# A change to a kernel

A Trainium2 kernel in Tile for eight cores. Each change is traced through the code before it is run; then its result is given, and at the end why.

## The inputs

From the reference program:

~~~python
kernel_name = 'mk_seq_preln_d1_jaxref_r4_29c9e0'
_drawn_inputs = setup_float32
def setup_float32(seed: int=0):
    np.random.seed(seed)
    _w = jnp.asarray
    def _L0_attn_setup():
        import jax, jax.numpy as jnp
        import numpy as np
        NUM_HEADS = 16
        def _l2_normalize_complex(z):
            n = jnp.sqrt(jnp.sum(jnp.abs(z) ** 2, axis=-1, keepdims=True))
            return z / n
        key = jax.random.key(0)
        k1, k2, k3, k4 = jax.random.split(key, 4)
        B, S, D = (4, 1024, 512)
        scale = 1.0 / np.sqrt(D)
        return {'x': jax.random.normal(k1, (B, S, D), dtype=jnp.float32), 'W_q': jax.random.normal(k2, (D, D), dtype=jnp.float32) * scale, 'W_kv': jax.random.normal(k3, (D, D), dtype=jnp.float32) * scale, 'W_o': jax.random.normal(k4, (D, D), dtype=jnp.float32) * scale}
    _L0_attn_in = _L0_attn_setup()
    def _L0_ffn_setup():
        import jax, jax.numpy as jnp
        import numpy as np
        B, S, H, I = (1, 64, 512, 1536)
        def _quantized_matmul(x, w, scale):
            wq = w.astype(jnp.float8_e4m3fn).astype(x.dtype)
            y = jnp.einsum('bsi,io->bso', x, wq)
            return y * scale
        key = jax.random.key(0)
        ks = jax.random.split(key, 7)
        return {'x': jax.random.normal(ks[0], (B, S, H), dtype=jnp.float32), 'gate_w': jax.random.normal(ks[1], (H, I), dtype=jnp.float32) * 0.02, 'up_w': jax.random.normal(ks[2], (H, I), dtype=jnp.float32) * 0.02, 'down_w': jax.random.normal(ks[3], (I, H), dtype=jnp.float32) * 0.02, 'gate_scale': jax.random.uniform(ks[4], (I,), dtype=jnp.float32, minval=0.5, maxval=1.5), 'up_scale': jax.random.uniform(ks[5], (I,), dtype=jnp.float32, minval=0.5, maxval=1.5), 'down_scale': jax.random.uniform(ks[6], (H,), dtype=jnp.float32, minval=0.5, maxval=1.5)}
    _L0_ffn_in = _L0_ffn_setup()
    _d = {'L0_attn_x': _L0_attn_in['x'], 'L0_attn_W_q': _L0_attn_in['W_q'], 'L0_attn_W_kv': _L0_attn_in['W_kv'], 'L0_attn_W_o': _L0_attn_in['W_o'], 'L0_ffn_gate_w': _L0_ffn_in['gate_w'], 'L0_ffn_up_w': _L0_ffn_in['up_w'], 'L0_ffn_down_w': _L0_ffn_in['down_w'], 'L0_ffn_gate_scale': _L0_ffn_in['gate_scale'], 'L0_ffn_up_scale': _L0_ffn_in['up_scale'], 'L0_ffn_down_scale': _L0_ffn_in['down_scale']}
    _x0 = _d['L0_attn_x']
    _d['L0_attn_x'] = jax.random.normal(jax.random.fold_in(jax.random.key(0), 1), (4, 512, 512), dtype=_x0.dtype)
    del _x0
    return _d
def setup_float32(seed=0):
    import zlib
    import numpy as np
    out = dict(_drawn_inputs(seed))
    spreads = {}
    factors = {}
    for name, (base, spread) in spreads.items():
        noise = np.random.default_rng([zlib.crc32(name.encode()), seed]).standard_normal(out[name].shape)
        drawn = base * np.exp(spread * noise) if base else spread * noise
        out[name] = jnp.asarray(drawn.astype(out[name].dtype))
    for name, factor in factors.items():
        out[name] = (out[name] * factor).astype(out[name].dtype)
    return out
def setup_inputs():
    return {k: jnp.asarray(v).astype(jnp.bfloat16) for k, v in setup_float32(0).items()}
~~~

## The kernel

This version passes the check below.

~~~python
import numpy as np
from concourse import mybir
from concourse.libnrt import (
    PhysicalAddress,
    get_dma_mask_from_physical,
    logical_to_physical_core_id,
)
BF = mybir.dt.bfloat16
F32 = mybir.dt.float32
U16 = mybir.dt.uint16
I32 = mybir.dt.int32
ACTF = mybir.ActivationFunctionType
ALU = mybir.AluOpType
AB = ("core_a", "core_b")
ALL = ("core_a", "core_b", "hbm")
def input_shard_spec():
    return {
        "L0_attn_x": (AB, "hbm", None),
        "L0_attn_W_q": (ALL, None),
        "L0_attn_W_o": (ALL, None),
        "L0_ffn_gate_w": ("hbm", AB),
        "L0_ffn_up_w": ("hbm", AB),
        "L0_ffn_down_w": (AB, "hbm"),
        "L0_ffn_down_scale": ("hbm",),
    }
def _bf16(a):
    import ml_dtypes
    return np.ascontiguousarray(a.astype(ml_dtypes.bfloat16))
def _constants():
    n = np.arange(32)
    re = np.zeros((32, 16))
    im = np.zeros((32, 16))
    g_rr = np.zeros((16, 32))
    g_ii = np.zeros((16, 32))
    g_x = np.zeros((16, 32))
    alt = (-1.0) ** n
    re[:, 0] = 1 / np.sqrt(32)
    im[:, 0] = alt / np.sqrt(32)
    g_rr[0] = 1 / 32
    g_ii[0] = alt / 32
    for j in range(1, 16):
        c = np.cos(2 * np.pi * j * n / 32)
        s = np.sin(2 * np.pi * j * n / 32)
        re[:, j] = np.sqrt(2 / 32) * c
        im[:, j] = -np.sqrt(2 / 32) * s
        g_rr[j] = c / 32
        g_ii[j] = -c / 32
        g_x[j] = -s / 32
    fwd = np.zeros((128, 128))
    for h in range(4):
        for r, m in enumerate((re, im)):
            fwd[h * 32 : h * 32 + 32, r * 64 + h * 16 : r * 64 + h * 16 + 16] = m
    inv = np.zeros((128, 3, 128))
    for h in range(4):
        for half in range(2):
            r = slice(half * 64 + h * 16, half * 64 + h * 16 + 16)
            for t, g in enumerate((g_rr, g_ii, g_x)):
                inv[r, t, h * 32 : h * 32 + 32] = g
    ones = np.kron(np.eye(8), np.ones((16, 16)))
    return _bf16(np.concatenate([np.eye(128), fwd, ones, inv.reshape(128, 384)], axis=1))
def _phys(arm, rank):
    lg = arm.logical - arm.logical % 8 + rank
    return logical_to_physical_core_id(lg, arm.node_id_4 & 1, trn_type="TRN2")
def _mask(arm, src, dst):
    return get_dma_mask_from_physical(_phys(arm, src), _phys(arm, dst))
def _send(cc, arm, dst, out_ap, in_ap, sem):
    pa = PhysicalAddress.from_phys(_phys(arm, dst), node_id=arm.node_id_4)
    cc.remote_dma(
        out_ap,
        in_ap,
        remote_sem=sem,
        pid=pa.pnc,
        routing_id=pa.rid,
        dma_engine_mask=_mask(arm, arm.logical % 8, dst),
    )
def kernel(tc, ins, outs):
    nc = tc.nc
    x_d, wq_d, wkv_d, wo_d = (ins["L0_attn_" + k] for k in ("x", "W_q", "W_kv", "W_o"))
    gw_d, uw_d, dw_d = (ins["L0_ffn_" + k] for k in ("gate_w", "up_w", "down_w"))
    gs_d, us_d, ds_d = (ins["L0_ffn_" + k] for k in ("gate_scale", "up_scale", "down_scale"))
    out = outs[0]
    const_d = nc.inline_tensor(_constants(), name="const_tab")
    ET = mybir.EngineType
    with (
        tc.sbuf_pool(name="w", bufs=1) as wp,
        tc.sbuf_pool(name="work", bufs=2) as sp,
        tc.psum_pool(name="pt", bufs=2) as pt,
        tc.psum_pool(name="pa", bufs=4) as pa,
        tc.psum_pool(name="po", bufs=1) as po,
        tc.manual_schedule(engines={ET.PE, ET.Activation, ET.DVE, ET.SP, ET.Pool}),
    ):
        qall, oall = (wp.tile([128, 8, 256], BF, name=n) for n in ("qall", "oall"))
        gall = [wp.tile([128, 8, 256], BF, name=f"gall{j}") for j in range(3)]
        uall = [wp.tile([128, 8, 256], BF, name=f"uall{j}") for j in range(3)]
        dall = wp.tile([128, 8, 768], BF, name="dall")
        carry = wp.tile([128, 4], F32, name="carry")
        yall = [wp.tile([128, 8, w], BF, name=f"yall{i}") for i, w in enumerate((512, 256, 256))]
        x_sb = wp.tile([128, 2, 512], BF, name="x_sb")
        const = wp.tile([128, 768], BF, name="const")
        raw = {k: wp.tile([128, 768], BF, name="raw_" + k) for k in "gud"}
        wraw = {k: wp.tile([64, 512], BF, name="w_" + k) for k in ("q", "o")}
        wkv_sb = wp.tile([128, 4, 512], BF, name="wkv_sb")
        dsc = wp.tile([128, 256], BF, name="dsc")
        scl = wp.tile([24, 128], BF, name="scl")
        ident, fwd, ones = const[:, 0:128], const[:, 128:256], const[:, 256:384]
        inv = const[:, 384:768].rearrange("p (t n) -> p t n", t=3)
        nc.sync.dma_start(out=x_sb[:, 0, :], in_=x_d[0, 0:128, :])
        nc.scalar.dma_start(out=const[:, 0:256], in_=const_d[:, 0:256])
        nc.sync.dma_start(out=x_sb[:, 1, :], in_=x_d[0, 128:256, :])
        nc.gpsimd.dma_start(out=wraw["q"][:], in_=wq_d[:, :])
        nc.scalar.dma_start(out=wkv_sb[:], in_=wkv_d[:, :].rearrange("(c p) d -> p c d", p=128))
        nc.gpsimd.dma_start(out=wraw["o"][:], in_=wo_d[:, :])
        nc.sync.dma_start(out=raw["g"][:].rearrange("p (k i) -> p k i", k=2), in_=gw_d[:, :].rearrange("(k p) i -> p k i", p=128))
        nc.scalar.preload_act_table_set("natural_log_exp_and_others")
        warm = wp.tile([128, 512], BF, name="warm")
        zero = wp.tile([128, 4], F32, name="zero")
        eps = wp.tile([128, 1], F32, name="eps")
        nc.vector.memset(warm[:], 0.0)
        nc.vector.memset(zero[:], 0.0)
        nc.vector.memset(eps[:], 1e-5)
        def warmup(n, pool=po, tag="o1"):
            ps = pool.tile([128, 512], F32, tag=tag, name="warm_ps")
            for k in range(n):
                nc.tensor.matmul(ps[:], lhsT=warm[:, 0:128], rhs=warm[:], start=k == 0, stop=k == n - 1)
        warmup(6)
        cc_cm = tc.collective(
            replica_groups=[list(range(8))],
            shared_outs=[qall[:], oall[:], dall[:], carry[:], *(t[:] for t in (*gall, *uall, *yall))],
            sems=14,
        )
        with cc_cm as cc:
            def gather(dst, src, i):
                inc = cc.remote_dma_broadcast_einops(
                    dst, src, remote_sem=cc.sems[i], repeat="R p f -> S p R f"
                )
                cc.wait_inc(cc.sems[i], inc, acquire=[dst])
            st = wp.tile([128, 2, 6], F32, name="st1")
            mv = wp.tile([128, 2, 2], F32, name="mv1")
            rs = wp.tile([128, 2], F32, name="rs1")
            xn = wp.tile([128, 2, 512], BF, name="xn1")
            xnT = wp.tile([128, 4, 256], BF, name="xnT")
            def stats(i):
                nc.vector.bn_stats(out=st[:, i, :], in_=x_sb[:, i, :])
                nc.vector.bn_aggr(out=mv[:, i, :], in_=st[:, i, :])
                nc.scalar.activation(out=rs[:, i : i + 1], in_=mv[:, i, 1:2], func=ACTF.Ln, bias=eps[:])
                nc.scalar.activation(out=rs[:, i : i + 1], in_=rs[:, i : i + 1], func=ACTF.Exp, scale=-0.5)
            def apply(i):
                nc.vector.tensor_scalar(
                    out=xn[:, i, :], in0=x_sb[:, i, :], scalar1=mv[:, i, 0:1], scalar2=rs[:, i : i + 1],
                    op0=ALU.subtract, op1=ALU.mult,
                )
                ps = pt.tile([128, 4, 128], BF, tag="tp", name="tp")
                for k in range(4):
                    nc.tensor.transpose(ps[:, k, :], xn[:, i, k * 128 : (k + 1) * 128], ident)
                return ps
            wsh = {k: wp.tile([128, 256], BF, name="wsh_" + k) for k in wraw}
            def prep(k, tag, evac):
                if k == "o":
                    ps = po.tile([128, 4, 64], BF, tag=tag, name="ps_wo")
                    for m in range(4):
                        nc.tensor.transpose(ps[:, m, :], wraw[k][:, m * 128 : (m + 1) * 128], ident[0:64, 0:64])
                else:
                    ps = po.tile([128, 4, 64], F32, tag=tag, name="ps_w")
                    for m in range(4):
                        nc.tensor.matmul(
                            ps[:, m, :].rearrange("p (r f) -> p r f", r=2),
                            lhsT=wraw[k][:, m * 128 : (m + 1) * 128],
                            rhs=fwd[0:64, :].rearrange("p (r f) -> p r f", r=2)[:, :, 0:32],
                            start=True,
                            stop=True,
                        )
                evac(out=wsh[k][:], in_=ps[:].rearrange("p a b -> p (a b)"))
            wkvT = wp.tile([128, 4, 512], BF, name="wkvT")
            def prep_kv(m, evac):
                ps = pa.tile([128, 2, 2, 2, 64], F32, tag="acc", name="ps_w")
                for c in range(4):
                    nc.tensor.matmul(
                        ps[:, c // 2, :, c % 2, :],
                        lhsT=wkv_sb[:, c, m * 128 : (m + 1) * 128],
                        rhs=fwd.rearrange("p (r f) -> p r f", r=2),
                        start=True,
                        stop=True,
                    )
                evac(out=wkvT[:, m, :], in_=ps[:].rearrange("p a b c d -> p (a b c d)"))
            stats(0)
            prep("q", "o0", nc.scalar.copy)
            gather(qall[:], wsh["q"][:], 1)
            nc.gpsimd.dma_start(out=const[:, 256:768], in_=const_d[:, 256:768])
            nc.gpsimd.dma_start(out=raw["u"][:].rearrange("p (k i) -> p k i", k=2), in_=uw_d[:, :].rearrange("(k p) i -> p k i", p=128))
            nc.gpsimd.dma_start(out=raw["d"][:].rearrange("p (j n) -> p j n", j=3), in_=dw_d[:, :].rearrange("(j p) n -> p j n", p=128))
            nc.gpsimd.dma_start(out=dsc[:], in_=ds_d[:].unsqueeze(0).to_broadcast([128, 256]))
            nc.gpsimd.dma_start(out=scl[0:12, :], in_=gs_d[:].rearrange("(c p) -> c p", p=128))
            nc.gpsimd.dma_start(out=scl[12:24, :], in_=us_d[:].rearrange("(c p) -> c p", p=128))
            warmup(1)
            nc.vector.bn_stats(out=st[:, 1, :], in_=x_sb[:, 1, :])
            t0 = apply(0)
            nc.vector.bn_aggr(out=mv[:, 1, :], in_=st[:, 1, :])
            nc.scalar.activation(out=rs[:, 1:2], in_=mv[:, 1, 1:2], func=ACTF.Ln, bias=eps[:])
            nc.scalar.activation(out=rs[:, 1:2], in_=rs[:, 1:2], func=ACTF.Exp, scale=-0.5)
            nc.vector.tensor_copy(out=xnT[:, :, 0:128], in_=t0[:])
            prep_kv(0, nc.scalar.copy)
            prep_kv(1, nc.scalar.copy)
            t1 = apply(1)
            prep_kv(2, nc.vector.tensor_copy)
            nc.scalar.copy(out=xnT[:, :, 128:256], in_=t1[:])
            prep_kv(3, nc.vector.tensor_copy)
            prep("o", "o0", nc.scalar.copy)
            gather(oall[:], wsh["o"][:], 2)
            warmup(3)
            qt = {k: [wp.tile([128, 768], BF, name=n + k) for n in ("ex_", "mg_", "t_", "q_")] for k in "gud"}
            def quantize(k, step):
                ex, mg, t, q = qt[k]
                eng = nc.vector if k == "g" else nc.gpsimd
                if step == 0:
                    nc.vector.tensor_scalar(
                        out=ex[:].bitcast(U16), in0=raw[k][:].bitcast(U16), scalar1=0x7F80, scalar2=None, op0=ALU.bitwise_and
                    )
                elif step == 1:
                    nc.vector.tensor_scalar(
                        out=mg[:], in0=ex[:], scalar1=2.0**-6, scalar2=24.0, op0=ALU.max, op1=ALU.mult
                    )
                elif step == 2:
                    eng.tensor_tensor(out=t[:], in0=raw[k][:], in1=mg[:], op=ALU.add)
                elif step == 3:
                    o, a, b = q[:], t[:], mg[:]
                    if k != "d":
                        o = o.rearrange("p (j k i) -> p j k i", j=3, k=2)
                        a, b = (v.rearrange("p (k j i) -> p j k i", j=3, k=2) for v in (a, b))
                    eng.tensor_tensor(out=o, in0=a, in1=b, op=ALU.subtract)
                else:
                    q3 = q[:].rearrange("p (j n) -> p j n", j=3)
                    eng.tensor_tensor(
                        out=q3, in0=q3, in1=dsc[:].unsqueeze(1).to_broadcast([128, 3, 256]), op=ALU.mult
                    )
            def gather_gu(which, j):
                dst, k, sem = (gall, "g", 4) if which == 0 else (uall, "u", 7)
                gather(dst[j][:], qt[k][3][:, j * 256 : (j + 1) * 256], sem + j)
            wqT = wp.tile([128, 2, 8, 128], BF, name="wqT")
            def repack(g):
                nc.vector.tensor_copy(
                    out=wqT[:, g, :, :].rearrange("p a (r f) -> p a r f", r=4),
                    in_=qall[:, 4 * g : 4 * g + 4, :].rearrange("p r (a f) -> p a r f", a=8),
                )
            def project(kind, g):
                ps = pa.tile([128, 2, 256], F32, tag="acc", name="ps")
                for r in range(2):
                    for k in range(4):
                        f0 = g * 256 + r * 128
                        lhsT = wkvT[:, k, f0 : f0 + 128] if kind == "kv" else wqT[:, g, 2 * k + r, :]
                        nc.tensor.matmul(ps[:, r, :], lhsT=lhsT, rhs=xnT[:, k, :], start=k == 0, stop=k == 3)
                sq = sp.tile([128, 2, 256], BF, tag="sq", name="sq")
                nc.scalar.activation(out=sq[:], in_=ps[:], func=ACTF.Square)
                return ps, sq
            def norms(sq):
                pn = pt.tile([128, 256], F32, tag="tp", name="pn")
                for r in range(2):
                    nc.tensor.matmul(pn[:], lhsT=ones, rhs=sq[:, r, :], start=r == 0, stop=r == 1)
                ln = sp.tile([128, 256], F32, tag="ln", name="ln")
                rn = sp.tile([128, 256], F32, tag="rn", name="rn")
                nc.scalar.activation(out=ln[:], in_=pn[:], func=ACTF.Ln)
                nc.scalar.activation(out=rn[:], in_=ln[:], func=ACTF.Exp, scale=-0.5)
                return rn
            tot = wp.tile([128, 4], F32, name="tot")
            kn = [wp.tile([128, 2, 256], BF, name=f"kn{g}") for g in range(2)]
            cs = {(g, i): wp.tile([128, 2, 128], BF, name=f"cs{g}{i}") for g in range(2) for i in range(2)}
            qn = [wp.tile([128, 2, 256], BF, name=f"qn{g}") for g in range(2)]
            def keys(g, kv):
                rn = norms(kv[1])
                for r in range(2):
                    nc.vector.scalar_tensor_tensor(
                        out=kn[g][:, r, :], in0=kv[0][:, r, :], scalar=1.0, in1=rn[:],
                        op0=ALU.mult, op1=ALU.mult, accum_out=tot[:, 2 * g + r : 2 * g + r + 1],
                    )
            def queries(g, qp):
                rn = norms(qp[1])
                nc.vector.tensor_tensor(
                    out=qn[g][:], in0=qp[0][:], in1=rn[:].unsqueeze(1).to_broadcast([128, 2, 256]), op=ALU.mult
                )
            def scan(g, i):
                for r in range(2):
                    n = kn[g][:, r, i * 128 : (i + 1) * 128]
                    nc.vector.tensor_tensor_scan(
                        out=cs[g, i][:, r, :], data0=n, data1=n,
                        initial=cs[g, 0][:, r, 127:128] if i else 0.0, op0=ALU.add, op1=ALU.bypass,
                    )
            for step in range(2):
                for k in "ug":
                    quantize(k, step)
            repack(0)
            repack(1)
            quantize("u", 2)
            quantize("u", 3)
            kv0 = project("kv", 0)
            kv1 = project("kv", 1)
            quantize("g", 2)
            quantize("g", 3)
            gather_gu(0, 0)
            keys(0, kv0)
            q0 = project("q", 0)
            keys(1, kv1)
            q1 = project("q", 1)
            for arm in tc.SwitchCoreId([ET.Pool]):
                r = arm.logical % 8
                if r % 2 == 0:
                    _send(cc, arm, r + 1, carry[:], tot[:], cc.sems[3])
                    _send(cc, arm, r, carry[:], zero[:], cc.sems[3])
                m = _mask(arm, r - r % 2, r)
                cc.wait_inc(cc.sems[3], bin(m).count("1"), acquire=[carry[:]])
            gather_gu(1, 0)
            gather_gu(0, 1)
            scan(0, 0)
            scan(1, 0)
            quantize("d", 0)
            quantize("d", 1)
            quantize("d", 2)
            gather_gu(1, 1)
            quantize("d", 3)
            gather_gu(0, 2)
            quantize("d", 4)
            gather_gu(1, 2)
            gather(dall[:], qt["d"][3][:], 10)
            queries(0, q0)
            queries(1, q1)
            pss = pt.tile([128, 24], BF, tag="tp", name="pss")
            nc.tensor.transpose(pss[:], scl[:], ident[0:24, 0:24])
            scT = wp.tile([128, 24], F32, name="scT")
            nc.scalar.copy(out=scT[:], in_=pss[:])
            warmup(6)
            vT = [wp.tile([128, 2, 2, 128], BF, name=f"vT{i}") for i in range(2)]
            x1 = [wp.tile([128, 512], F32, name=f"x1_{i}") for i in range(2)]
            xn2T = [wp.tile([128, 4, 128], BF, name=f"xn2T{i}") for i in range(2)]
            wos, prods, vps = [None, None], {}, [None, None]
            def products(i, g):
                tk = slice(i * 128, (i + 1) * 128)
                c = cs[g, i]
                if i:
                    scan(g, 1)
                else:
                    for r in range(2):
                        nc.vector.tensor_scalar(
                            out=c[:, r, :], in0=c[:, r, :], scalar1=carry[:, g * 2 + r : g * 2 + r + 1],
                            scalar2=None, op0=ALU.add,
                        )
                pr = sp.tile([128, 2, 2, 128], BF, tag=f"pr{g}", name="pr")
                for a in range(2):
                    nc.vector.tensor_tensor(
                        out=pr[:, a, :, :], in0=c[:], in1=qn[g][:, a, tk].unsqueeze(1).to_broadcast([128, 2, 128]),
                        op=ALU.mult,
                    )
                prods[i, g] = pr
            def inverse(i, g):
                if g == 0:
                    vps[i] = [pa.tile([128, 2, 128], F32, tag="acc", name="ps_v") for _ in range(2)]
                pr = prods[i, g]
                for n, (a, b, t) in enumerate(((0, 0, 0), (1, 1, 1), (0, 1, 2), (1, 0, 2))):
                    for h in range(2):
                        rows = slice(h * 64, h * 64 + 64)
                        nc.tensor.matmul(
                            vps[i][h][:, g, :], lhsT=inv[rows, t, :], rhs=pr[rows, a, b, :], start=n == 0, stop=n == 3
                        )
            def evacuate_values(i, engs):
                for h in range(2):
                    engs[h](out=vT[i][:, h, :, :], in_=vps[i][h][:])
            def project_out(i):
                wos[i] = []
                for half in range(2):
                    w = slice(half * 256, half * 256 + 256)
                    ps = po.tile([128, 256], F32, tag=f"o{half}", name="ps_o")
                    nc.tensor.matmul(ps[:], lhsT=ident, rhs=x_sb[:, i, w], start=True, stop=False)
                    for n, (h, g) in enumerate(((0, 0), (0, 1), (1, 0), (1, 1))):
                        nc.tensor.matmul(
                            ps[:].rearrange("p (r f) -> p r f", r=4),
                            lhsT=vT[i][:, h, g, :],
                            rhs=oall[:].rearrange("p r (m f) -> p r m f", m=4)[:, 4 * half : 4 * half + 4, 2 * g + h, :],
                            start=False,
                            stop=n == 3,
                        )
                    wos[i].append(ps)
            def tiny(name, dt=F32):
                return sp.tile([128, 1], dt, tag=name, name=name)
            def newton_rsqrt(y, var):
                v, nh, sh, t = tiny("v"), tiny("nh"), tiny("sh", I32), tiny("t")
                nc.vector.tensor_scalar(out=v[:], in0=var, scalar1=1e-5, scalar2=None, op0=ALU.add)
                nc.vector.tensor_scalar(
                    out=sh[:], in0=v[:].bitcast(I32), scalar1=1, scalar2=None, op0=ALU.logical_shift_right
                )
                nc.vector.tensor_scalar(out=nh[:], in0=v[:], scalar1=-0.5, scalar2=None, op0=ALU.mult)
                nc.vector.tensor_scalar(
                    out=y.bitcast(I32), in0=sh[:], scalar1=-1.0, scalar2=float(0x5F3759DF), op0=ALU.mult, op1=ALU.add
                )
                for _ in range(3):
                    nc.vector.scalar_tensor_tensor(out=t[:], in0=y, scalar=nh[:], in1=y, op0=ALU.mult, op1=ALU.mult)
                    nc.vector.scalar_tensor_tensor(out=y, in0=t[:], scalar=1.5, in1=y, op0=ALU.add, op1=ALU.mult)
            def stats2(i):
                st, mv = sp.tile([128, 2, 6], F32, tag="st", name="st"), sp.tile([128, 2], F32, tag="mv", name="mv")
                y, nb = tiny("y"), tiny("nb")
                for h in range(2):
                    nc.vector.bn_stats(out=st[:, h, :], in_=wos[i][h][:])
                nc.vector.bn_aggr(out=mv[:], in_=st[:])
                if i == 0:
                    nc.scalar.activation(out=y[:], in_=mv[:, 1:2], func=ACTF.Ln, bias=eps[:])
                    nc.scalar.activation(out=y[:], in_=y[:], func=ACTF.Exp, scale=-0.5)
                else:
                    newton_rsqrt(y[:], mv[:, 1:2])
                nc.vector.scalar_tensor_tensor(
                    out=nb[:], in0=mv[:, 0:1], scalar=-1.0, in1=y[:], op0=ALU.mult, op1=ALU.mult
                )
                return mv, y, nb
            def apply2(i, mv, y, nb):
                xn = sp.tile([128, 512], BF, tag="xn2", name="xn2")
                nc.vector.tensor_scalar(
                    out=xn[:, 0:256], in0=wos[i][0][:], scalar1=mv[:, 0:1], scalar2=y[:], op0=ALU.subtract, op1=ALU.mult
                )
                nc.scalar.activation(out=xn[:, 256:512], in_=wos[i][1][:], func=ACTF.Identity, bias=nb[:], scale=y[:])
                return xn
            def keep_residual(i):
                for h in range(2):
                    nc.scalar.copy(out=x1[i][:, h * 256 : h * 256 + 256], in_=wos[i][h][:])
            def transpose2(i, xn, engs):
                for h in range(2):
                    ps = pt.tile([128, 2, 128], BF, tag="tp", name="tp2")
                    for k in range(2):
                        f0 = (2 * h + k) * 128
                        nc.tensor.transpose(ps[:, k, :], xn[:, f0 : f0 + 128], ident)
                    engs[h](out=xn2T[i][:, 2 * h : 2 * h + 2, :], in_=ps[:])
            fT = [wp.tile([128, 12, 128], BF, name=f"fT{i}") for i in range(2)]
            order = [(ab, j) for j in range(3) for ab in range(4)]
            def gate_up(i, pair):
                ps = pa.tile([128, 2, 2, 128], F32, tag="acc", name="ps_f")
                for q in range(2):
                    ab, j = order[2 * pair + q]
                    for w, wall in enumerate((gall, uall)):
                        for k in range(4):
                            h, kk = divmod(k, 2)
                            nc.tensor.matmul(
                                ps[:, q, w, :],
                                lhsT=wall[j][:, 2 * ab + h, kk * 128 : (kk + 1) * 128],
                                rhs=xn2T[i][:, k, :],
                                start=k == 0,
                                stop=k == 3,
                            )
                return ps
            def activate(i, pair, ps):
                for q in range(2):
                    ab, j = order[2 * pair + q]
                    c = 3 * ab + j
                    sg = sp.tile([128, 128], BF, tag=f"sg{q}", name="sg")
                    nc.scalar.activation(out=sg[:], in_=ps[:, q, 0, :], func=ACTF.Silu, scale=scT[:, c : c + 1])
                    nc.vector.scalar_tensor_tensor(
                        out=fT[i][:, 2 * pair + q, :], in0=ps[:, q, 1, :], scalar=scT[:, 12 + c : 13 + c], in1=sg[:],
                        op0=ALU.mult, op1=ALU.mult,
                    )
            def ffn_in(i, pair):
                activate(i, pair, gate_up(i, pair))
            def down(i, tag, half=None):
                ps = (pa if tag == "acc" else po).tile([128, 512], F32, tag=tag, name="ps_d")
                for n in range(12):
                    ab, j = order[n]
                    if half is None:
                        o, rhs = ps[:].rearrange("p (h n) -> p h n", h=2), dall[:, 2 * ab : 2 * ab + 2, j * 256 : (j + 1) * 256]
                    else:
                        o, rhs = ps[:, 0:256], dall[:, 2 * ab + half, j * 256 : (j + 1) * 256]
                    nc.tensor.matmul(o, lhsT=fT[i][:, n, :], rhs=rhs, start=n == 0, stop=n == 11)
                return ps
            def finish(ps, i, n, c0, width):
                w = slice(c0, c0 + width)
                mine = yall[n][:, 0, :]
                nc.vector.tensor_tensor(out=mine, in0=ps[:, :width], in1=x1[i][:, w], op=ALU.add)
                sem = cc.sems[11 + n]
                for arm in tc.SwitchCoreId([ET.Pool, ET.SP]):
                    r = arm.logical % 8
                    if r:
                        _send(cc, arm, 0, yall[n][:, r, :], mine, sem)
                    else:
                        inc = sum(bin(_mask(arm, k, 0)).count("1") for k in range(1, 8))
                        cc.wait_inc(sem, inc, acquire=[yall[n][:]])
                        nc.sync.dma_start(
                            out=out[:, :, :].rearrange("b (h i p) f -> p (b h) i f", h=2, i=2)[:, :, i, w],
                            in_=yall[n][:],
                        )
            products(0, 0)
            inverse(0, 0)
            products(0, 1)
            inverse(0, 1)
            evacuate_values(0, (nc.scalar.copy, nc.scalar.copy))
            products(1, 0)
            project_out(0)
            inverse(1, 0)
            warmup(2, pt, "tp")
            ln0 = stats2(0)
            products(1, 1)
            inverse(1, 1)
            warmup(3, pt, "tp")
            xn0 = apply2(0, *ln0)
            transpose2(0, xn0, (nc.vector.tensor_copy, nc.vector.tensor_copy))
            nc.scalar.preload_act_table_set("silu_and_others")
            evacuate_values(1, (nc.scalar.copy, nc.scalar.copy))
            ffn_in(0, 0)
            keep_residual(0)
            ffn_in(0, 1)
            project_out(1)
            p2 = gate_up(0, 2)
            ln1 = stats2(1)
            activate(0, 2, p2)
            xn1 = apply2(1, *ln1)
            keep_residual(1)
            for p in range(3, 6):
                ffn_in(0, p)
            transpose2(1, xn1, (nc.scalar.copy, nc.scalar.copy))
            ffn_in(1, 0)
            d0 = down(0, "acc")
            ffn_in(1, 1)
            finish(d0, 0, 0, 0, 512)
            for p in range(2, 6):
                ffn_in(1, p)
            finish(down(1, "o0", 0), 1, 1, 0, 256)
            finish(down(1, "o1", 1), 1, 2, 256, 256)
~~~

## The check

Each version is built for the chip and then run in the instruction-level simulator with its race detector on. The run must end, and the outputs must be finite and agree with the reference within bounds. A version can fail by a data race, a semaphore race, a deadlock, NaN or inf, wrong values, a read of memory that it has not written, or a refusal by the build. The simulator fills memory that was never written with NaN and refuses most reads of bytes that still belong to an earlier tile. Tile gives a tile its slot at its first write; tiles of one tag take their slots in the order in which the code first writes them, while other ready work may be reordered; a deadlock over slots is found when the kernel is built.

## Change 1, to the kernel above

~~~diff
--- before.py
+++ after.py
@@ -22,6 +22,7 @@
         "L0_ffn_up_w": ("hbm", AB),
         "L0_ffn_down_w": (AB, "hbm"),
         "L0_ffn_down_scale": ("hbm",),
+        "L0_ffn_up_scale": (AB,),
     }
 def _bf16(a):
     import ml_dtypes
@@ -101,7 +102,9 @@
         wraw = {k: wp.tile([64, 512], BF, name="w_" + k) for k in ("q", "o")}
         wkv_sb = wp.tile([128, 4, 512], BF, name="wkv_sb")
         dsc = wp.tile([128, 256], BF, name="dsc")
-        scl = wp.tile([24, 128], BF, name="scl")
+        scl = wp.tile([12, 128], BF, name="scl")
+        ush = wp.tile([128, 3], F32, name="ush")
+        ush_raw = wp.tile([128, 3], BF, name="ush_raw")
         ident, fwd, ones = const[:, 0:128], const[:, 128:256], const[:, 256:384]
         inv = const[:, 384:768].rearrange("p (t n) -> p t n", t=3)
         nc.sync.dma_start(out=x_sb[:, 0, :], in_=x_d[0, 0:128, :])
@@ -149,6 +152,8 @@
                     out=xn[:, i, :], in0=x_sb[:, i, :], scalar1=mv[:, i, 0:1], scalar2=rs[:, i : i + 1],
                     op0=ALU.subtract, op1=ALU.mult,
                 )
+                return turn(i)
+            def turn(i):
                 ps = pt.tile([128, 4, 128], BF, tag="tp", name="tp")
                 for k in range(4):
                     nc.tensor.transpose(ps[:, k, :], xn[:, i, k * 128 : (k + 1) * 128], ident)
@@ -189,8 +194,8 @@
             nc.gpsimd.dma_start(out=raw["u"][:].rearrange("p (k i) -> p k i", k=2), in_=uw_d[:, :].rearrange("(k p) i -> p k i", p=128))
             nc.gpsimd.dma_start(out=raw["d"][:].rearrange("p (j n) -> p j n", j=3), in_=dw_d[:, :].rearrange("(j p) n -> p j n", p=128))
             nc.gpsimd.dma_start(out=dsc[:], in_=ds_d[:].unsqueeze(0).to_broadcast([128, 256]))
-            nc.gpsimd.dma_start(out=scl[0:12, :], in_=gs_d[:].rearrange("(c p) -> c p", p=128))
-            nc.gpsimd.dma_start(out=scl[12:24, :], in_=us_d[:].rearrange("(c p) -> c p", p=128))
+            nc.gpsimd.dma_start(out=scl[:], in_=gs_d[:].rearrange("(c p) -> c p", p=128))
+            nc.gpsimd.dma_start(out=ush_raw[:], in_=us_d[:].rearrange("(j p) -> p j", p=128))
             warmup(1)
             nc.vector.bn_stats(out=st[:, 1, :], in_=x_sb[:, 1, :])
             t0 = apply(0)
@@ -200,14 +205,25 @@
             nc.vector.tensor_copy(out=xnT[:, :, 0:128], in_=t0[:])
             prep_kv(0, nc.scalar.copy)
             prep_kv(1, nc.scalar.copy)
-            t1 = apply(1)
+            nc.vector.tensor_scalar(
+                out=xn[:, 1, :], in0=x_sb[:, 1, :], scalar1=mv[:, 1, 0:1], scalar2=rs[:, 1:2],
+                op0=ALU.subtract, op1=ALU.mult,
+            )
             prep_kv(2, nc.vector.tensor_copy)
+            prep_kv(3, nc.vector.tensor_copy)
+            t1 = turn(1)
             nc.scalar.copy(out=xnT[:, :, 128:256], in_=t1[:])
-            prep_kv(3, nc.vector.tensor_copy)
             prep("o", "o0", nc.scalar.copy)
             gather(oall[:], wsh["o"][:], 2)
             warmup(3)
             qt = {k: [wp.tile([128, 768], BF, name=n + k) for n in ("ex_", "mg_", "t_", "q_")] for k in "gud"}
+            dus = wp.tile([128, 768], BF, name="dus")
+            def down_scales():
+                nc.scalar.copy(out=ush[:], in_=ush_raw[:])
+                for j in range(3):
+                    nc.scalar.activation(
+                        out=dus[:, j * 256 : (j + 1) * 256], in_=dsc[:], func=ACTF.Copy, scale=ush[:, j : j + 1]
+                    )
             def quantize(k, step):
                 ex, mg, t, q = qt[k]
                 eng = nc.vector if k == "g" else nc.gpsimd
@@ -228,10 +244,7 @@
                         a, b = (v.rearrange("p (k j i) -> p j k i", j=3, k=2) for v in (a, b))
                     eng.tensor_tensor(out=o, in0=a, in1=b, op=ALU.subtract)
                 else:
-                    q3 = q[:].rearrange("p (j n) -> p j n", j=3)
-                    eng.tensor_tensor(
-                        out=q3, in0=q3, in1=dsc[:].unsqueeze(1).to_broadcast([128, 3, 256]), op=ALU.mult
-                    )
+                    eng.tensor_tensor(out=q[:], in0=q[:], in1=dus[:], op=ALU.mult)
             def gather_gu(which, j):
                 dst, k, sem = (gall, "g", 4) if which == 0 else (uall, "u", 7)
                 gather(dst[j][:], qt[k][3][:, j * 256 : (j + 1) * 256], sem + j)
@@ -283,20 +296,23 @@
                         out=cs[g, i][:, r, :], data0=n, data1=n,
                         initial=cs[g, 0][:, r, 127:128] if i else 0.0, op0=ALU.add, op1=ALU.bypass,
                     )
-            for step in range(2):
-                for k in "ug":
-                    quantize(k, step)
+            quantize("g", 0)
+            quantize("g", 1)
             repack(0)
             repack(1)
-            quantize("u", 2)
-            quantize("u", 3)
             kv0 = project("kv", 0)
             kv1 = project("kv", 1)
+            quantize("u", 0)
+            quantize("u", 1)
+            quantize("u", 2)
             quantize("g", 2)
+            quantize("u", 3)
             quantize("g", 3)
             gather_gu(0, 0)
             keys(0, kv0)
             q0 = project("q", 0)
+            quantize("d", 0)
+            quantize("d", 1)
             keys(1, kv1)
             q1 = project("q", 1)
             for arm in tc.SwitchCoreId([ET.Pool]):
@@ -309,9 +325,6 @@
             gather_gu(1, 0)
             gather_gu(0, 1)
             scan(0, 0)
-            scan(1, 0)
-            quantize("d", 0)
-            quantize("d", 1)
             quantize("d", 2)
             gather_gu(1, 1)
             quantize("d", 3)
@@ -320,12 +333,14 @@
             gather_gu(1, 2)
             gather(dall[:], qt["d"][3][:], 10)
             queries(0, q0)
+            down_scales()
+            scan(1, 0)
             queries(1, q1)
-            pss = pt.tile([128, 24], BF, tag="tp", name="pss")
-            nc.tensor.transpose(pss[:], scl[:], ident[0:24, 0:24])
-            scT = wp.tile([128, 24], F32, name="scT")
+            pss = pt.tile([128, 12], BF, tag="tp", name="pss")
+            nc.tensor.transpose(pss[:], scl[:], ident[0:12, 0:12])
+            scT = wp.tile([128, 12], F32, name="scT")
             nc.scalar.copy(out=scT[:], in_=pss[:])
-            warmup(6)
+            warmup(9)
             vT = [wp.tile([128, 2, 2, 128], BF, name=f"vT{i}") for i in range(2)]
             x1 = [wp.tile([128, 512], F32, name=f"x1_{i}") for i in range(2)]
             xn2T = [wp.tile([128, 4, 128], BF, name=f"xn2T{i}") for i in range(2)]
@@ -350,7 +365,7 @@
                 prods[i, g] = pr
             def inverse(i, g):
                 if g == 0:
-                    vps[i] = [pa.tile([128, 2, 128], F32, tag="acc", name="ps_v") for _ in range(2)]
+                    vps[i] = [pt.tile([128, 2, 128], F32, tag="tp", name="ps_v") for _ in range(2)]
                 pr = prods[i, g]
                 for n, (a, b, t) in enumerate(((0, 0, 0), (1, 1, 1), (0, 1, 2), (1, 0, 2))):
                     for h in range(2):
@@ -426,34 +441,35 @@
             fT = [wp.tile([128, 12, 128], BF, name=f"fT{i}") for i in range(2)]
             order = [(ab, j) for j in range(3) for ab in range(4)]
             def gate_up(i, pair):
-                ps = pa.tile([128, 2, 2, 128], F32, tag="acc", name="ps_f")
-                for q in range(2):
-                    ab, j = order[2 * pair + q]
-                    for w, wall in enumerate((gall, uall)):
+                banks = []
+                for wall in (gall, uall):
+                    ps = pa.tile([128, 4, 128], F32, tag="acc", name="ps_f")
+                    banks.append(ps)
+                    for q in range(2):
+                        ab, j = order[2 * pair + q]
                         for k in range(4):
                             h, kk = divmod(k, 2)
                             nc.tensor.matmul(
-                                ps[:, q, w, :],
+                                ps[:, q, :],
                                 lhsT=wall[j][:, 2 * ab + h, kk * 128 : (kk + 1) * 128],
                                 rhs=xn2T[i][:, k, :],
                                 start=k == 0,
                                 stop=k == 3,
                             )
-                return ps
-            def activate(i, pair, ps):
+                return banks
+            def activate(i, pair, banks):
+                sg = sp.tile([128, 2, 128], BF, tag="sg", name="sg", bufs=3)
                 for q in range(2):
                     ab, j = order[2 * pair + q]
                     c = 3 * ab + j
-                    sg = sp.tile([128, 128], BF, tag=f"sg{q}", name="sg")
-                    nc.scalar.activation(out=sg[:], in_=ps[:, q, 0, :], func=ACTF.Silu, scale=scT[:, c : c + 1])
-                    nc.vector.scalar_tensor_tensor(
-                        out=fT[i][:, 2 * pair + q, :], in0=ps[:, q, 1, :], scalar=scT[:, 12 + c : 13 + c], in1=sg[:],
-                        op0=ALU.mult, op1=ALU.mult,
-                    )
+                    nc.scalar.activation(out=sg[:, q, :], in_=banks[0][:, q, :], func=ACTF.Silu, scale=scT[:, c : c + 1])
+                nc.vector.tensor_tensor(
+                    out=fT[i][:, 2 * pair : 2 * pair + 2, :], in0=banks[1][:, 0:2, :], in1=sg[:], op=ALU.mult
+                )
             def ffn_in(i, pair):
                 activate(i, pair, gate_up(i, pair))
             def down(i, tag, half=None):
-                ps = (pa if tag == "acc" else po).tile([128, 512], F32, tag=tag, name="ps_d")
+                ps = (pt if tag == "tp" else po).tile([128, 512], F32, tag=tag, name="ps_d")
                 for n in range(12):
                     ab, j = order[n]
                     if half is None:
@@ -482,33 +498,36 @@
             inverse(0, 0)
             products(0, 1)
             inverse(0, 1)
+            warmup(2)
             evacuate_values(0, (nc.scalar.copy, nc.scalar.copy))
             products(1, 0)
             project_out(0)
-            inverse(1, 0)
-            warmup(2, pt, "tp")
+            warmup(3, pa, "acc")
             ln0 = stats2(0)
-            products(1, 1)
-            inverse(1, 1)
-            warmup(3, pt, "tp")
             xn0 = apply2(0, *ln0)
             transpose2(0, xn0, (nc.vector.tensor_copy, nc.vector.tensor_copy))
             nc.scalar.preload_act_table_set("silu_and_others")
-            evacuate_values(1, (nc.scalar.copy, nc.scalar.copy))
-            ffn_in(0, 0)
+            p0 = gate_up(0, 0)
+            products(1, 1)
+            activate(0, 0, p0)
             keep_residual(0)
             ffn_in(0, 1)
+            inverse(1, 0)
+            inverse(1, 1)
+            evacuate_values(1, (nc.scalar.copy, nc.vector.tensor_copy))
+            ffn_in(0, 2)
             project_out(1)
-            p2 = gate_up(0, 2)
+            p3 = gate_up(0, 3)
             ln1 = stats2(1)
-            activate(0, 2, p2)
+            activate(0, 3, p3)
+            p4 = gate_up(0, 4)
             xn1 = apply2(1, *ln1)
+            activate(0, 4, p4)
             keep_residual(1)
-            for p in range(3, 6):
-                ffn_in(0, p)
-            transpose2(1, xn1, (nc.scalar.copy, nc.scalar.copy))
+            ffn_in(0, 5)
+            transpose2(1, xn1, (nc.scalar.copy, nc.vector.tensor_copy))
             ffn_in(1, 0)
-            d0 = down(0, "acc")
+            d0 = down(0, "tp")
             ffn_in(1, 1)
             finish(d0, 0, 0, 0, 512)
             for p in range(2, 6):
~~~

### Trace

1. Hunks in order.
 - Shard spec: `L0_ffn_up_scale` is split over `AB`.
 - Tiles: `scl` shrinks to [12,128]; `ush` (F32) and `ush_raw` (BF) [128,3] are new.
 - `turn(i)` is split out of `apply`; it touches a `tp` tile, `xn` and PE.
 - Loads: `scl[:]` from `gs_d`, `ush_raw` from `us_d`.
 - Prologue: the second half's transposes move behind `prep_kv(3)`.
 - `dus` [128,768] BF and `down_scales()` are new; `quantize("d", 4)` reads `dus` instead of `dsc`.
 - The quantize steps, `scan(1,0)` and the new `down_scales()` call are placed; `pss`/`scT` go to 12 columns; `warmup(9)`.
 - `inverse` takes `tp`; `gate_up` takes two `acc` tiles per pair; `sg` is [128,2,128] with `bufs=3`; `down` may take `tp`.
 - The tail order of products, inverse, gate_up, evacuation and transposes changes.

2. Shard and shapes. 1536 over four gives 384 = 3·128, so `us_d[:].rearrange("(j p) -> p j", p=128)` is [128,3]. `down_w` is split by `(AB, "hbm")`, so each core holds 384 rows as `(j p) n` and 256 columns. Row j·128+p has scale `ush[p, j]`, and `dus[p, j*256+n] = dsc[p,n]*ush[p,j]` is the right factor. Is silu(g)·(u·s_u) times W equal to silu(g)·u times (s_u·W)? Yes, s_u is per row of W. The algebra closes. The DMA has a strided last source dim of 384 elements; the Trainium skill's DMA page says such a dim lowers to one descriptor per element, which is slow and, at 384, far below the descriptor limit.

3. `scl` and `scT`. `scl[:]` takes 12 rows of 128 from the unsplit gate scale. The transpose of [12,128] with `ident[0:12, 0:12]` gives `pss` [128,12]. `activate` uses `scT[:, c : c + 1]` with c = 3·ab+j, at most 11. Nothing reads `12 + c` any longer. Closes.

4. Prologue order. `tp` gets `t0`, then `t1` in `turn(1)`. `xn[:, 1, :]` is written by the inlined `tensor_scalar` before `turn(1)` reads it; `rs[:,1:2]` and `mv[:,1]` are written above. `acc` takes four `prep_kv` tiles, one per slot, each evacuated. Closes.

5. `dus`: who writes it before the first read? The only write is in `down_scales()`: `out=dus[:, j * 256 : (j + 1) * 256]` on ScalarE, three trips covering columns 0–255, 256–511, 512–767. The only read is `eng.tensor_tensor(out=q[:], in0=q[:], in1=dus[:], op=ALU.mult)`, step 4 for "d", on GpSimd.
 The order of calls after the change, with the two unchanged lines that lie between the hunks filled in from the kernel: `quantize("d", 2)`, `gather_gu(1, 1)`, `quantize("d", 3)`, `gather_gu(0, 2)`, `quantize("d", 4)`, `gather_gu(1, 2)`, `gather(dall[:], qt["d"][3][:], 10)`, `queries(0, q0)`, `down_scales()`.
 Do the hunk numbers really leave `quantize("d", 4)` in that place? The hunk at old line 309 covers nine lines and ends with `quantize("d", 3)` at 317; the next starts at 320 with `gather_gu(1, 2)`. Lines 318 and 319 are `gather_gu(0, 2)` and `quantize("d", 4)`, untouched.
 So the read is traced before any write of `dus`.

6. Could dependency tracking turn this round? Dependencies come from the access history in the order of the code. At the read, `dus` has no earlier write, so there is no read-after-write edge; the later ScalarE writes gain a write-after-read edge on the GpSimd read. They therefore wait for it. `down_scales()` is called once, `dus` has one tile and no memset, and the kernel runs no loop around this block. No schedule that keeps these dependencies places a write first. All 768 columns are read unwritten. A slot is assigned at the first write, so the read even precedes the tile's placement. The suspicion holds.

7. `ush`, by contrast: `ush_raw` is loaded early, `nc.scalar.copy(out=ush[:], in_=ush_raw[:])` precedes the three activations, and `dsc` is loaded before. These are in order among themselves; only the call stands too late.

8. Other quantize moves. `quantize("g",0)` and `("g",1)` precede `("g",2)`; u runs 0,1,2,3; d runs 0,1,2,3. `repack` reads `qall` after its gather. `gather_gu(0,0)` follows `("g",3)`, and `gather_gu(1,0)` follows `("u",3)`. `scan(1,0)` follows `keys(1, kv1)` and precedes `products(0,1)`, which adds `carry` to `cs[1,0]`. Closes.

9. PSUM slots. Pools: `tp` 2, `acc` 4, `o0` and `o1` one each, 8 banks.
 `acc` after the four projections: one warmup tile, then two per pair. `p0` needs slots freed by `keys` and `queries`. Pair 3 is activated before `p4 = gate_up(0, 4)` requires its slots; at most two pairs, four tiles, are live. No cycle.
 `tp`: after `pss`, `vps[0]` takes both slots and is evacuated by `evacuate_values(0, ...)`; two `tp2` tiles follow; then `vps[1]` in both, evacuated before `transpose2(1)`; then `d0`. No cycle.
 `o1`: `warmup(2)` precedes `project_out(0)`; `keep_residual(0)` precedes `project_out(1)`; `keep_residual(1)` precedes the last `down` calls.

10. Bank flags. In `gate_up` the q=0 chain of four matmuls ends before q=1 starts in the same bank, so the later `start` clears only bits of a finished sum. The Trainium skill's PSUM page says data stays when bits are cleared. `inverse` writes row halves h=0 and h=1 to separate tiles, hence separate banks. `banks[1][:, 0:2, :]` is the only PSUM input of the new `tensor_tensor`; columns 2 and 3 are never read. `bufs=3` on `sg` is a builder argument that the printed lines do not define.

11. Weighing. Scales, slots and banks come out sound. Step 5's read stands on every schedule: `quantize("d", 4)` consumes `dus` before `down_scales()` writes it. The unwritten read comes ahead of any NaN it would send through `dall`; a refusal at build because the tile has no slot yet is the nearest alternative. Forecast: a failure by a read of never-written memory.

Verdict before the run: it reads memory that it has not written, or goes out of bounds (chance of passing: 3 in 100).

### Result

The version read memory that it had not written, or went out of bounds.

~~~text
concourse.bass_interp.WorkerFailure: Worker process crashed during simulation: 1 (exit code 1), 2 (exit code 1), 3 (exit code 1), 4 (exit code 1), 5 (exit code 1), 6 (exit code 1), 7 (exit code 1), 8 (exit code 1)
Worker 1 raised RuntimeError: Attempt to read data for sbuf tensor dus_254 (id: 54) accessed memory that's uninitialized
(The other workers' errors are in this exception's `raised`, and on stderr.)
~~~

## Trying a fix

Steps 5 and 6 found this fault: the `dus_254` of worker 1's message is the tile `dus`, read by `quantize("d", 4)` ahead of its only writer. The repair must put `down_scales()` before that read; deleting the product would lose the change's purpose.

~~~diff
--- before.py
+++ after.py
@@ -330,9 +330,9 @@
             quantize("d", 3)
             gather_gu(0, 2)
+            down_scales()
             quantize("d", 4)
             gather_gu(1, 2)
             gather(dall[:], qt["d"][3][:], 10)
             queries(0, q0)
-            down_scales()
             scan(1, 0)
             queries(1, q1)
~~~

The three ScalarE activations now write all 768 columns of `dus` before GpSimd reads them, and `ush_raw` and `dsc` are loaded much earlier, so ScalarE waits on nothing that follows. No tile or semaphore count is added. The remaining risks are a fault later in the reordered tail that the first stop hid, and the extra bf16 rounding of `dus` against the bounds. The slots and scales traced closed, so a pass is expected. Chance of passing: 88 in 100.

The patched version passed the check.

The run confirms that, with `down_scales()` called ahead of `quantize("d", 4)`, the program ends within bounds; the patched version was not run on a chip. This cures the fault and keeps the change's folded scales. It gives up letting the activations of `queries(0, q0)` go ahead of the four ScalarE instructions of `down_scales()` in call order. The added call and the removed call were run only together. The try says that the repair must move `down_scales()`, which is too strict: what must hold is that the write comes before the read in the code. Moving `quantize("d", 4)` and the gather of `dall` below `down_scales()` would give that order as well; it was not run.

## Why change 1 failed

Dependencies follow the order in which the code traces accesses. A read traced before every write has no producer, and a later write can only be ordered after it. That order, together with the check's refusal of unwritten reads, decides the case.

Before the change the same step multiplied by `dsc[:]`, which a DMA load traced far above had already filled.

A chip would be harmed too: `q` would be multiplied by whatever bytes lay in the slot, and the wrong down weights would be gathered into `dall` on every core.

The trace in hindsight. Steps 5 and 6 decided it: the place of the unchanged `quantize("d", 4)` was worked out from the hunk line numbers.

One clause of step 6 is neither confirmed nor refuted by the run: "A slot is assigned at the first write, so the read even precedes the tile's placement." The build gave a program and the simulator read the tile as placed memory, so step 11's alternative, "a refusal at build", did not occur.

Step 2 is wrong about the shape of the scale load: in `us_d[:].rearrange("(j p) -> p j", p=128)` the last dim has 3 elements at a step of 128, and 384 is the count over all 128 partitions. Its conclusion about the descriptor limit stands.

The failing version was built, which already showed that step 9's slots do not deadlock and that the builder takes `bufs=3`; its run stopped before settling the values that rest on steps 9 and 10. The patched version leaves those lines alone, passed the check and settles them for the simulator.

To carry over. When a change gives a consumer a new precomputed operand through a helper, find the helper's call and every unchanged consumer call between the hunks, and check that the helper is called first in the code.
